# A change to a kernel

A Trainium2 kernel in raw Bass. Each change is traced through the code before it is run; then its result is given, and at the end why.

## The inputs

The reference program's inputs, by name, type and shape:

~~~text
x: float32 [4, 512, 256]
cond_1024: float32 [4, 256]
ctx_1024: float32 [4, 1601, 256]
L0_xcond_w_ada: float32 [256, 2304]
L0_xcond_b_ada: float32 [2304]
L0_xcond_w_qkv: float32 [256, 768]
L0_xcond_b_qkv: float32 [768]
L0_xcond_w_so: float32 [256, 256]
L0_xcond_b_so: float32 [256]
L0_xcond_w_q: float32 [256, 256]
L0_xcond_b_q: float32 [256]
L0_xcond_w_kv: float32 [256, 512]
L0_xcond_b_kv: float32 [512]
L0_xcond_w_co: float32 [256, 256]
L0_xcond_b_co: float32 [256]
L0_xcond_w_m1: float32 [256, 2048]
L0_xcond_b_m1: float32 [2048]
L0_xcond_w_m2: float32 [1024, 256]
L0_xcond_b_m2: float32 [256]
~~~

## The kernel

This version passes the check below. Parts that the changes do not touch are left out, as marked.

~~~python
from contextlib import ExitStack
import concourse.bass as bass
from concourse import mybir
F32 = mybir.dt.float32
BF16 = mybir.dt.bfloat16
ALU = mybir.AluOpType
ACT = mybir.ActivationFunctionType
AX_X = mybir.AxisListType.X
P = 128
HEADS = 16
HD = 16
TOPK = 16
SHIFT = 64
COMBO = 6
PARTS = 3
KROWS = COMBO * HD
BROWS = KROWS + PARTS
LOWEST = -3.4028234663852886e38
BIG = 2.0 ** 100
EPS = 1e-6
def build(nc, x, cond, ctx, w_ada, b_ada, w_qkv, b_qkv, w_so, b_so, w_q, b_q, w_kv, b_kv,
          w_co, b_co, w_m1, b_m1, w_m2, b_m2, out):
    B, L, C = x.shape
    LC = ctx.shape[1]
    HID = w_m2.shape[0]
    KC = C // P
    NT = L // P
    NK = -(-LC // P)
    KLAST = LC - (NK - 1) * P
    U = B * HEADS
    PAIRS = U // 2
    NMOD = w_ada.shape[1] // P
    QSCALE = float(HD) ** -0.5
    HC = HID // P
    with ExitStack() as top:
        used = {}
        def unique(name):
            used[name] = used.get(name, 0) + 1
            return name if used[name] == 1 else f"{name}_{used[name]}"
        def sbuf(stack, name, shape, dt=F32):
            return stack.enter_context(nc.sbuf_tensor(unique(name), shape, dt))
        def psum(stack, name, shape, dt=F32):
            return stack.enter_context(nc.psum_tensor(unique(name), shape, dt))
        fresh = []
        def sem(stack, name):
            fresh.append(stack.enter_context(nc.semaphore(unique(name))))
            return fresh[-1]
        def set_to_one(eng):
            for s in fresh:
                eng.sem_inc(s, 1)
            fresh.clear()
        s_begun = top.enter_context(nc.semaphore("s_begun"))
        def at(count):
            return count + 1
        s_held = top.enter_context(nc.semaphore("s_held"))
        qs_d = nc.dram_tensor("qs_d", [U * HD, COMBO, L], BF16)
        ks_d = nc.dram_tensor("ks_d", [U * HD, COMBO, L], BF16)
        vs_d = nc.dram_tensor("vs_d", [U, P, NT * HD], F32)
        qc_d = nc.dram_tensor("qc_d", [U * HD, COMBO, L], BF16)
        kc_d = nc.dram_tensor("kc_d", [U * HD, COMBO, LC], BF16)
        vc_d = nc.dram_tensor("vc_d", [U, P, NK * HD], F32)
        os_d = nc.dram_tensor("os_d", [2, U * HD, L], F32)
        oc_d = nc.dram_tensor("oc_d", [2, 2, U * HD, L], F32)
        xs = sbuf(top, "xs", [P, B, NT, C])
        ident = sbuf(top, "ident", [P, P])
        identb = sbuf(top, "identb", [P, P], BF16)
        negbig = sbuf(top, "negbig", [P, P], BF16)
        ones = sbuf(top, "ones", [P, P])
        modT = sbuf(top, "modT", [P, NMOD, B])
        gate = sbuf(top, "gate", [P, 3, B, C])
        mhalf = sbuf(top, "mhalf", [P, NT])
        GT = 512 // P
        NG = -(-NK // GT)
        def column(v):
            return v.rearrange("(n p) -> p n", p=P)
        def row(v):
            return v.rearrange("(o n) -> o n", o=1)
        def load_context(sp, b, cs, s_c):
            cb = ctx[bass.ds(b, 1), :, :].rearrange("o r c -> (o r) c")
            sp.dma_start(cs[:, 0:NK - 1, :],
                         cb[0:(NK - 1) * P, :].rearrange("(t p) c -> p t c", p=P)).then_inc(s_c, 16)
            sp.dma_start(cs[0:KLAST, NK - 1, :], cb[(NK - 1) * P:LC, :]).then_inc(s_c, 16)
        early = top.enter_context(ExitStack())
        wqkv = sbuf(early, "wqkv", [P, KC, 3 * C])
        wkv = sbuf(early, "wkv", [P, KC, 2 * C])
        bqk = sbuf(early, "bqk", [P, 2 * KC])
        bk = sbuf(early, "bk", [P, KC])
        bvs = sbuf(early, "bvs", [1, C])
        bvc = sbuf(early, "bvc", [1, C])
        cs = sbuf(early, "cs", [P, NK, C])
# ... lines 91 to 104 stand in the diff
            @block.sync
            def _(sp):
                set_to_one(sp)
# ... lines 108 to 115 stand in the diff
                    sp.dma_start(xs[:, b, 0:NT - 1, :],
                                 x[b, SHIFT:L - SHIFT, :].rearrange("(t p) c -> p t c", p=P)).then_inc(s_x, 16)
                    sp.dma_start(xs[0:SHIFT, b, NT - 1, :], x[b, L - SHIFT:L, :]).then_inc(s_x, 16)
                    sp.dma_start(xs[SHIFT:P, b, NT - 1, :], x[b, 0:SHIFT, :]).then_inc(s_x, 16)
                load_context(sp, 0, cs, s_c)
                sp.dma_start(wkv[:, :, :], w_kv.rearrange("(k p) n -> p k n", p=P)).then_inc(s_we, 16)
                sp.dma_start(bk[:, :], column(b_kv[0:C]), allow_slow_non_contiguous=True).then_inc(s_we, 16)
                sp.dma_start(bvc[:, :], row(b_kv[C:2 * C])).then_inc(s_we, 16)
                sp.dma_start(wqkv[:, :, :], w_qkv.rearrange("(k p) n -> p k n", p=P)).then_inc(s_we, 16)
                sp.dma_start(bqk[:, :], column(b_qkv[0:2 * C]), allow_slow_non_contiguous=True).then_inc(s_we, 16)
                sp.dma_start(bvs[:, :], row(b_qkv[2 * C:3 * C])).then_inc(s_we, 16)
                sp.wait_ge(s_x, at(48 * B))
            @block.gpsimd
            def _(pool):
                nc.gpsimd.memset(ident[:, :], 0.0).then_inc(s_id, 1)
                nc.gpsimd.memset(mhalf[:, :], -0.5)
                pool.wait_ge(s_id, at(1))
                nc.gpsimd.affine_select(out=ident[:, :], in_=ident[:, :], compare_op=ALU.not_equal,
                                        fill=1.0, base=0, pattern=[[-1, P]],
                                        channel_multiplier=1).then_inc(s_id, 1)
                pool.wait_ge(s_id, at(2))
                nc.gpsimd.tensor_copy(identb[:, :], ident[:, :]).then_inc(s_id, 1)
# ... lines 138 to 158 stand in the diff
                for n in range(3 * B):
                    dve.wait_ge(s_g, at(n + 1))
                    nc.vector.tensor_copy(gate[:, n // B, n % B, :], psG[n % 2][:, 0:C]).then_inc(s_gc, 1)
# ... lines 162 to 183 stand in the diff
            t["mv"] = sbuf(s, "mv", [P, NT, 2])
            t["ve"] = sbuf(s, "ve", [P, NT])
            t["rs"] = sbuf(s, "rs", [P, NT])
            t["xn"] = sbuf(s, "xn", [P, NT, C])
            t["hT"] = sbuf(s, "hT", [P, KC, L])
            t["psX"] = [psum(s, f"psX{k}", [P, L]) for k in range(KC)]
            for n in ("stats", "aggr", "var", "rstd", "xnorm", "turned", "hready"):
                t[n] = sem(s, "s_" + n)
            return t
        def norm_vector(dve, t, b, added=None, n=None):
            for w in range(NT):
                if added is not None:
                    dve.wait_ge(added, at(n + w + 1))
                    dve.sem_inc(s_held, 1)
                nc.vector.bn_stats(t["st"][:, w, :], xs[:, b, w, :]).then_inc(t["stats"], 1)
            for w in range(NT):
                dve.wait_ge(t["stats"], at(NT * b + w + 1))
                dve.sem_inc(s_held, 1)
                nc.vector.bn_aggr(t["mv"][:, w, :], t["st"][:, w, :]).then_inc(t["aggr"], 1)
            dve.wait_ge(t["rstd"], at(b + 1))
            dve.wait_ge(t["turned"], at(KC * NT * b))
            for w in range(NT):
                nc.vector.tensor_scalar(t["xn"][:, w, :], xs[:, b, w, :], t["mv"][:, w, 0:1],
                                        t["rs"][:, w:w + 1], ALU.subtract, ALU.mult).then_inc(t["xnorm"], 1)
        def norm_pool(pool, t, b):
            pool.wait_ge(t["aggr"], at(NT * (b + 1)))
            pool.wait_ge(t["xnorm"], at(NT * b))
            pool.sem_inc(s_held, 1)
            nc.gpsimd.tensor_scalar(t["ve"][:, :], t["mv"][:, :, 1], EPS, None, ALU.add).then_inc(t["var"], 1)
            pool.wait_ge(t["var"], at(b + 1))
            nc.gpsimd.tensor_tensor(t["rs"][:, :], t["ve"][:, :], mhalf[:, :], ALU.pow).then_inc(t["rstd"], 1)
        def norm_tensor(pe, t, b):
            pe.wait_ge(t["hready"], at(KC * b))
            for w in range(NT):
                pe.wait_ge(t["xnorm"], at(NT * b + w + 1))
                for k in range(KC):
                    nc.tensor.transpose(t["psX"][k][:, w * P:(w + 1) * P], t["xn"][:, w, k * P:(k + 1) * P],
                                        ident[:, :]).then_inc(t["turned"], 1)
        def norm_scalar(act, t, b, which, used, uses):
            act.wait_ge(t["turned"], at(KC * NT * (b + 1)))
            act.wait_ge(used, at(uses * b))
            for k in range(KC):
                nc.scalar.activation(t["hT"][:, k, :], t["psX"][k][:, :], ACT.Identity,
                                     bias=modT[:, (3 * which) * KC + k, bass.ds(b, 1)],
                                     scale=modT[:, (3 * which + 1) * KC + k, bass.ds(b, 1)]).then_inc(t["hready"], 1)
        def split_buffers(s):
            t = {"psP": [psum(s, f"psP{k}", [P, L]) for k in range(2)],
                 "T": [sbuf(s, f"T{k}", [P, L]) for k in range(2)],
                 "R": [sbuf(s, f"R{k}", [P, L]) for k in range(2)],
                 "Pt": [sbuf(s, f"Pt{k}", [P, PARTS, L], BF16) for k in range(2)]}
            for n in ("prod", "biased", "part1", "rest", "part2", "part3"):
                t[n] = sem(s, "s_" + n)
            t["parted"] = [sem(s, f"s_parted{k}") for k in range(2)]
            return t
        def split_tensor(pe, t, b, J, j, n, lhs, rhs):
            pe.wait_ge(t["biased"], at(J * b if j < 2 else J * b + j - 1))
            for k in range(KC):
                mm = nc.tensor.matmul(t["psP"][j % 2][:, 0:n], lhs(k), rhs(k), start=(k == 0), stop=(k == KC - 1))
            mm.then_inc(t["prod"], 1)
        def split_scalar(act, t, b, J, j, n, bias, scale):
            act.wait_ge(t["prod"], at(J * b + j + 1))
            act.wait_ge(t["rest"], at(J * b if j < 2 else J * b + j - 1))
            nc.scalar.activation(t["T"][j % 2][:, 0:n], t["psP"][j % 2][:, 0:n], ACT.Identity,
                                 bias=bias, scale=scale).then_inc(t["biased"], 1)
        def split_vector(dve, t, b, J, j, n, up):
            T, R, Pt = t["T"][j % 2], t["R"][j % 2], t["Pt"][j % 2]
            first = 0 if up else PARTS - 1
            g = J * b + j
            dve.wait_ge(t["biased"], at(g + 1))
            dve.wait_ge(t["parted"][j % 2], at(16 * PARTS * (J // 2 * b + j // 2)))
            nc.vector.tensor_copy(Pt[:, first, 0:n], T[:, 0:n]).then_inc(t["part1"], 1)
            dve.wait_ge(t["part1"], at(g + 1))
            dve.wait_ge(t["part3"], at(J * b if j < 2 else g - 1))
            nc.vector.tensor_tensor(R[:, 0:n], T[:, 0:n], Pt[:, first, 0:n], ALU.subtract).then_inc(t["rest"], 1)
            dve.wait_ge(t["rest"], at(g + 1))
            nc.vector.tensor_copy(Pt[:, 1, 0:n], R[:, 0:n]).then_inc(t["part2"], 1)
        def split_pool(pool, t, b, J, j, n, up):
            R, Pt = t["R"][j % 2], t["Pt"][j % 2]
            last = PARTS - 1 if up else 0
            pool.wait_ge(t["part2"], at(J * b + j + 1))
            nc.gpsimd.tensor_tensor(Pt[:, last, 0:n], R[:, 0:n], Pt[:, 1, 0:n], ALU.subtract).then_inc(t["part3"], 1)
        def split_sync(sp, t, b, J, j, n, dram, chunk, c0, up):
            sp.wait_ge(t["part3"], at(J * b + j + 1))
            sp.sem_inc(s_held, 1)
            for c, m in ((0, 3), (3, 2), (5, 1)):
                a = 0 if up else PARTS - m
                sp.dma_start(dram[bass.ds(b * C + chunk * P, P), c:c + m, c0:c0 + n],
                             t["Pt"][j % 2][:, a:a + m, 0:n]).then_inc(t["parted"][j % 2], 16)
        def add_buffers(s):
            t = {"psV": [psum(s, f"psV{k}", [P, 512]) for k in range(2)],
                 "tmp": [sbuf(s, f"tmp{k}", [P, C]) for k in range(2)]}
            for n in ("summed", "gated", "added"):
                t[n] = sem(s, "s_" + n)
            return t
        def add_tensor(pe, t, n, y, bias, lhs, rhs, chunks, first=False):
            if not first:
                pe.wait_ge(t["gated"], at(n - 1))
            ps = t["psV"][y][:, 0:C]
            nc.tensor.matmul(ps, ones[0:1, :], bias, start=True, stop=False)
            for k in range(chunks):
                mm = nc.tensor.matmul(ps, lhs(k), rhs(k), start=False, stop=(k == chunks - 1))
            mm.then_inc(t["summed"], 1)
        def add_vector(dve, t, n, y, b, w, which, first=False):
# ... lines 287 to 289 left out
            nc.vector.tensor_tensor(t["tmp"][y][:, :], t["psV"][y][:, 0:C],
                                    gate[:, which, bass.ds(b, 1), :], ALU.mult).then_inc(t["gated"], 1)
            dve.wait_ge(t["gated"], at(n + 1))
            xt = xs[:, b, w, :]
            nc.vector.tensor_tensor(xt, xt, t["tmp"][y][:, :], ALU.add).then_inc(t["added"], 1)
        def divide_buffers(s):
            t = {n: sbuf(s, n, [P, KC, L]) for n in ("oU", "oL", "oR", "oT")}
            for n in ("fetched", "inverted", "divided"):
                t[n] = sem(s, "s_" + n)
            return t
        def divide_sync(sp, t, b, dram):
            sp.wait_ge(t["divided"], at(b))
            for z, dst in enumerate((t["oU"], t["oL"])):
                sp.dma_start(dst[:, :, :], dram[z, bass.ds(b * C, C), :].rearrange("(k p) l -> p k l", p=P)
                             ).then_inc(t["fetched"], 16)
        def divide_vector(dve, t, b, k):
# ... lines 306 to 308 left out
            if k == KC - 1:
                dve.wait_ge(t["inverted"], at(KC * (b + 1)))
                nc.vector.tensor_tensor(t["oT"][:, :, :], t["oU"][:, :, :], t["oR"][:, :, :], ALU.mult
# ... lines 312 to 314 left out
        with ExitStack() as s:
# ... lines 316 to 322 left out
            psV = [psum(s, f"psV{k}", [P, 512]) for k in range(2)]
            s_bs, s_z, s_v, s_vc, s_vcd, s_vsd = (
                sem(s, n) for n in ("s_bs", "s_z", "s_v", "s_vc", "s_vcd", "s_vsd"))
            s_turned, s_ct = (sem(s, n) for n in ("s_cturned", "s_ct"))
# ... lines 327 to 330 left out
            rows = [min(P, LC - kt * P) for kt in range(NK)]
# ... lines 332 to 377 left out
            def _(dve):
# ... lines 379 to 396 left out
                nc.vector.tensor_scalar(bqks[:, 0:KC], bqk[:, 0:KC], QSCALE, None, ALU.mult).then_inc(s_bs, 1)
# ... lines 398 to 401 left out
            def _(act):
# ... lines 403 to 406 left out
                with act.Fori(0, B) as b:
                    for j in range(JC):
# ... lines 409 to 411 left out
                        for kt in beside(j):
                            act.wait_ge(s_v, at(NV * b + kt + 1))
                            nc.scalar.copy(vhc[0:rows[kt], :, kt, :],
                                           head_major(psV[kt % 2][0:rows[kt], 0:C])).then_inc(s_vc, 1)
                        if j == JC - 3:
                            norm_scalar(act, t, b, 0, s_v, NV)
                    for j in range(JC, J):
# ... lines 419 to 422 left out
                        for m in beside(j):
                            act.wait_ge(s_v, at(NV * b + m + 1))
                            nc.scalar.copy(vhs[:, :, m - NK, :], head_major(psV[m % 2][:, 0:C])).then_inc(s_vc, 1)
            @block.tensor
            def _(pe):
                pe.wait_ge(s_begun, 1)
                def context_transposes(b, start):
# ... lines 430 to 432 left out
                    for g in range(NG):
                        for k in range(KC):
                            pe.wait_ge(s_ct, at(JC * b if g == 0 else JC * b + KC * (g - 1) + k + 1))
                            for kt in range(g * GT, min(NK, (g + 1) * GT)):
                                r = rows[kt]
                                tr = nc.tensor.transpose(psX[k][:, (kt - g * GT) * P:(kt - g * GT) * P + r],
                                                         cs[0:r, kt, k * P:(k + 1) * P], ident[0:r, 0:r])
                            tr.then_inc(s_turned, 1)
                def values(b, m, r, bias, lhs, rhs):
                    pe.wait_ge(s_vc, at(NV * b if m < 2 else NV * b + m - 1))
                    nc.tensor.matmul(psV[m % 2][0:r, 0:C], ones[0:1, 0:r], bias, start=True, stop=False)
                    for k in range(KC):
                        mm = nc.tensor.matmul(psV[m % 2][0:r, 0:C], lhs(k), rhs(k), start=False, stop=(k == KC - 1))
                    mm.then_inc(s_v, 1)
                def body(b, more):
                    for j in range(JC):
# ... lines 449 to 452 left out
                        for kt in beside(j):
                            values(b, kt, rows[kt], bvc[:, :], lambda k: cT[:, k, kt * P:kt * P + rows[kt]],
                                   lambda k: wkv[:, k, C:2 * C])
# ... lines 456 to 460 left out
                    for j in range(JC, J):
# ... lines 462 to 465 left out
                        values(b, NK + w, P, bvs[:, :], lambda k: t["hT"][:, k, w * P:(w + 1) * P],
                               lambda k: wqkv[:, k, 2 * C:3 * C])
# ... lines 468 to 472 left out
        def parts_of_minus(pool, s_chain, n0, m, nm, r1, mp):
            for n in range(5):
                pool.wait_ge(s_chain, at(n0 + n))
                if n == 0:
                    pool.sem_inc(s_held, 1)
                    ins = nc.gpsimd.tensor_scalar(nm, m, -1.0, None, ALU.mult)
# ... lines 479 to 497 left out
        with ExitStack() as s:
            G = 4
# ... lines 500 to 502 left out
            Q = [sbuf(s, f"Q{k}", [P, G * L], BF16) for k in range(NS)]
            K = [sbuf(s, f"K{k}", [P, G * L], BF16) for k in range(NS)]
            V = [sbuf(s, f"V{k}", [P, G, NT * HD]) for k in range(NS)]
            VO = [sbuf(s, f"VO{k}", [P, G * NT, 4 * HD]) for k in range(NS)]
# ... lines 507 to 512 left out
            psS = [psum(s, f"psS{y}", [P, L]) for y in range(2)]
            psT = psum(s, "psT", [P, G * L], BF16)
            psB = [psum(s, f"psB{y}", [P, L]) for y in range(2)]
            psO = [psum(s, f"psO{y}", [P, L]) for y in range(2)]
            s_ld = [sem(s, f"s_ld{k}") for k in range(NS)]
            s_st = [sem(s, f"s_st{r}") for r in range(G // 2)]
            (s_set, s_vo, s_sc, s_mx, s_chain, s_mt, s_qb, s_b, s_e, s_pv, s_ol) = (
                sem(s, n) for n in ("s_set", "s_vo", "s_sc", "s_mx", "s_chain", "s_mt", "s_qb", "s_b", "s_e",
# ... lines 521 to 529 left out
            def _(sp):
                set_to_one(sp)
                def load(g, k):
                    rows = bass.ds(g * (G * HD), G * HD)
                    for dst, src in ((K[k], ks_d), (Q[k], qs_d)):
                        sp.dma_start(dst[0:KROWS, :].rearrange("r (u l) -> r u l", l=L),
                                     src[rows, :, :].rearrange("(u d) c l -> (d c) u l", d=HD)).then_inc(s_ld[k], 16)
# ... lines 537 to 599 left out
            def _(act):
                def body(g, k, i, left):
                    for j in range(G):
# ... lines 603 to 606 left out
                        if j % 2:
# ... lines 608 to 610 left out
                            nc.scalar.copy(OL[r][:, :], psO[r][0:4 * HD, :]).then_inc(s_ol, 1)
                groups(act, body)
            @block.tensor
            def _(pe):
                def scores(g, i, y, j):
# ... lines 616 to 618 left out
                    for w in range(NT):
                        c = slice(j * L + w * P, j * L + (w + 1) * P)
                        mm = nc.tensor.matmul(psS[j % 2][:, w * P:(w + 1) * P], Q[y][0:KROWS, c], K[y][0:KROWS, c],
                                              start=True, stop=True)
                    mm.then_inc(s_sc, 1)
                def maxima(g, y):
                    pe.wait_ge(s_chain, at(5 * (g + 1)))
                    for w in range(G * NT):
                        tr = nc.tensor.transpose(psT[0:PARTS, w * P:(w + 1) * P], mp[y % 2][:, w, :], identb[:, :])
                    tr.then_inc(s_mt, 1)
                def shifted(g, y, j):
# ... lines 630 to 633 left out
                    for w in range(NT):
                        c = slice(j * L + w * P, j * L + (w + 1) * P)
                        mm = nc.tensor.matmul(psB[j % 2][:, w * P:(w + 1) * P], K[y][0:BROWS, c], Q[y][0:BROWS, c],
                                              start=True, stop=True)
                    mm.then_inc(s_b, 1)
                def product(g, y, j):
# ... lines 640 to 645 left out
                    for w in range(NT):
                        mm = nc.tensor.matmul(psO[j // 2][0:4 * HD, w * P:(w + 1) * P], VO[y][:, j * NT + w, :],
# ... lines 648 to 650 left out
                    mm.then_inc(s_pv, 1)
# ... lines 652 to 668 left out
        def cross_attention():
# ... lines 670 to 680 left out
            rows = [min(P, LC - kt * P) for kt in range(NK)]
            with ExitStack() as s:
                Q = [sbuf(s, f"Q{k}", [P, L], BF16) for k in range(NS)]
                K = [sbuf(s, f"K{k}", [P, LC], BF16) for k in range(NS)]
                V = [sbuf(s, f"V{k}", [P, NK, HD]) for k in range(NS)]
                VO = [sbuf(s, f"VO{k}", [P, NK, 2 * HD]) for k in range(NS)]
# ... lines 687 to 704 left out
                N = [[sbuf(s, f"N{r}_{w}", [P, LCE], BF16) for w in range(NT)] for r in range(2)]
                psS = psum(s, "psS", [P, 4 * 512])
                psT = psum(s, "psT", [P, 1024], BF16)
                psB = [psum(s, f"psB{k}", [P, 512]) for k in range(2)]
                psO = psum(s, "psO", [P, 512])
                s_ld = [sem(s, f"s_ld{k}") for k in range(NS)]
                s_st = [sem(s, f"s_st{y}") for y in range(2)]
                (s_set, s_vo, s_sc, s_ev, s_pick, s_own, s_runs, s_top, s_most, s_ok, s_redo, s_chain, s_mt, s_qb, s_b, s_e, s_pv,
                 s_ol) = (sem(s, n) for n in (
# ... lines 714 to 727 left out
                def _(sp):
# ... lines 729 to 758 left out
                    sp.dma_start(bm1[:, :], column(b_m1), allow_slow_non_contiguous=True).then_inc(s_wl, 16)
# ... lines 760 to 765 left out
                def _(pool):
# ... lines 767 to 776 left out
                    def front(u, k):
# ... lines 778 to 782 left out
                        nc.gpsimd.tensor_tensor(both[:, :], cnt[r][:, :, 0], cnt[r][:, :, 1], ALU.add
                                                ).then_inc(s_chain, 1)
                        pool.wait_ge(s_chain, at(8 * u + 1))
                        nc.gpsimd.tensor_tensor(half[:, :], both[:, 0:2], both[:, 2:4], ALU.add).then_inc(s_chain, 1)
                        pool.wait_ge(s_chain, at(8 * u + 2))
                        nc.gpsimd.tensor_tensor(mp[r][:, 0, 0:1], half[:, 0:1], half[:, 1:2], ALU.add
# ... lines 789 to 811 left out
                def _(dve):
# ... lines 813 to 831 left out
                    def choice(u, r, w, part):
# ... lines 833 to 847 left out
                        else:
                            dve.wait_ge(s_top, at(FT * n + 3))
                            dve.sem_inc(s_held, 1)
                            nc.vector.tensor_scalar(reach[:, :, :], cands[w][:, :, :], b[:, 7:8], 0.0, ALU.is_ge,
                                                    ALU.add, accum_out=cnt[r][:, w, 0:1]).then_inc(s_top, 1)
                            nc.vector.tensor_scalar(reach8[:, :], cands[w][:, :, 7], b[:, 7:8], 0.0, ALU.is_ge,
                                                    ALU.add, accum_out=cnt[r][:, w, 1:2]).then_inc(s_top, 1)
# ... lines 855 to 916 left out
                def _(act):
                    def copy_scores(u, r, w):
                        act.wait_ge(s_sc, at(NT * u + w + 1))
                        nc.scalar.copy(S[r][w][:, 0:LC], psS[:, 0:LC]).then_inc(s_ev, 1)
                    def exps(u, k, tiles):
                        for kt in tiles:
                            act.wait_ge(s_pv, at(NK * u if k == 0 and kt < NW else NK * u + kt - NW + 1))
                            act.wait_ge(s_b, at(NK * u + kt + 1))
                            nc.scalar.activation(W[0:rows[kt], (k * NK + kt) % NW, :], psB[kt % 2][0:rows[kt], :],
                                                 ACT.Exp).then_inc(s_e, 1)
                    def rows_into_q(u, k):
                        act.wait_ge(s_mt, at(u + 1))
                        nc.scalar.copy(Q[k][KROWS:CROWS, :], psT[0:1 + PARTS, 0:L]).then_inc(s_qb, 1)
                    def step(u, k, i, left):
# ... lines 931 to 939 left out
                        if k % 2:
# ... lines 941 to 943 left out
                            nc.scalar.copy(OL[y][:, :], psO[:, :]).then_inc(s_ol, 1)
# ... lines 945 to 951 left out
                def _(pe):
                    def scores(u, w, k, i):
# ... lines 954 to 956 left out
                        for c in range(0, LC, 512):
                            n = min(512, LC - c)
                            mm = nc.tensor.matmul(psS[:, c:c + n], Q[k][0:KROWS, w * P:(w + 1) * P],
                                                  K[k][0:KROWS, c:c + n], start=True, stop=True)
                        mm.then_inc(s_sc, 1)
                    def maxima(u, r):
                        pe.wait_ge(s_chain, at(8 * (u + 1)))
                        for w in range(NT):
                            tr = nc.tensor.transpose(psT[0:1 + PARTS, w * P:(w + 1) * P], mp[r][:, w, :],
                                                     identb[:, :])
                        tr.then_inc(s_mt, 1)
                    def shifted(u, k, kt):
                        r, m = k % 2, rows[kt]
# ... lines 970 to 972 left out
                        for w in range(NT):
                            mm = nc.tensor.matmul(psB[kt % 2][0:m, w * P:(w + 1) * P], N[r][w][:, kt * P:kt * P + m],
                                                  negbig[:, :], start=False, stop=True,
                                                  skip_group_check=True)
                        mm.then_inc(s_b, 1)
                    def product(u, k, kt):
                        r, m = k % 2, rows[kt]
# ... lines 980 to 1012 left out
        with ExitStack() as s:
# ... lines 1014 to 1016 left out
            wso = sbuf(s, "wso", [P, KC, C])
            bso = sbuf(s, "bso", [1, C])
            wq = sbuf(s, "wq", [P, KC, C])
            bq = sbuf(s, "bq", [P, KC])
            bqs = sbuf(s, "bqs", [P, KC])
            s_w, s_bs = (sem(s, n) for n in ("s_w", "s_bs"))
# ... lines 1023 to 1025 left out
            def _(sp):
                set_to_one(sp)
                sp.sem_inc(s_begun, 1)
                sp.dma_start(wso[:, :, :], w_so.rearrange("(k p) n -> p k n", p=P)).then_inc(s_w, 16)
                sp.dma_start(bso[:, :], row(b_so)).then_inc(s_w, 16)
                sp.dma_start(wq[:, :, :], w_q.rearrange("(k p) n -> p k n", p=P)).then_inc(s_w, 16)
                sp.dma_start(bq[:, :], column(b_q), allow_slow_non_contiguous=True).then_inc(s_w, 16)
# ... lines 1033 to 1053 left out
            def _(dve):
                dve.wait_ge(s_begun, 2)
                dve.wait_ge(s_w, at(64))
                nc.vector.tensor_scalar(bqs[:, :], bq[:, :], QSCALE, None, ALU.mult).then_inc(s_bs, 1)
# ... lines 1058 to 1082 left out
            def _(pe):
                pe.wait_ge(s_begun, 2)
                pe.wait_ge(s_w, at(64))
# ... lines 1086 to 1102 left out
        wco = sbuf(top, "wco", [P, KC, C])
        bco = sbuf(top, "bco", [1, C])
        wm1 = sbuf(top, "wm1", [P, KC, 2 * HID])
        bm1 = sbuf(top, "bm1", [P, 2 * HC])
        wm2 = sbuf(top, "wm2", [P, HC, C])
        bm2 = sbuf(top, "bm2", [1, C])
        s_wl = sem(top, "s_wl")
        odd = [sbuf(top, f"odd{z}", [P, KC, L]) for z in range(2)]
        s_odd = sem(top, "s_odd")
        def fetch_both(sp, b):
            sp.wait_ge(o["divided"], at(B + b))
            sp.sem_inc(s_held, 1)
            for z in range(2):
                for a, dst in enumerate(((o["oU"], o["oL"])[z], odd[z])):
                    sp.dma_start(dst[:, :, :], oc_d[a, z, bass.ds(b * C, C), :]
                                 .rearrange("(k p) l -> p k l", p=P)).then_inc(s_odd, 16)
        def add_parts(pool, b):
            pool.wait_ge(s_odd, at(16 * 4 * (b + 1)))
            pool.sem_inc(s_held, 1)
            for even, z in ((o["oU"], 0), (o["oL"], 1)):
                nc.gpsimd.tensor_tensor(even[:, :, :], even[:, :, :], odd[z][:, :, :], ALU.add
                                        ).then_inc(o["fetched"], 16)
        cross_attention()
        with ExitStack() as s:
# ... lines 1127 to 1130 left out
            psA = [psum(s, f"psA{k}", [P, L]) for k in range(2)]
            psU = [psum(s, f"psU{k}", [P, L]) for k in range(2)]
            s_u, s_sa, s_gl, s_out = (sem(s, n) for n in ("s_u", "s_sa", "s_gl", "s_out"))
# ... lines 1134 to 1165 left out
            def _(dve):
# ... lines 1167 to 1171 left out
                def glu(b, j):
                    n = HC * b + j
                    dve.wait_ge(s_sa, at(n + 1))
                    nc.vector.scalar_tensor_tensor(out=uT[:, j, :], in0=psU[j % 2][:, :],
                                                   scalar=bm1[:, HC + j:HC + j + 1], in1=SA[j % 2][:, :],
                                                   op0=ALU.add, op1=ALU.mult).then_inc(s_gl, 1)
# ... lines 1178 to 1212 left out
            def _(pe):
# ... lines 1214 to 1219 left out
                def up(b, j):
                    pe.wait_ge(s_gl, at(HC * b if j < 2 else HC * b + j - 1))
                    for ps, c in ((psA, j * P), (psU, HID + j * P)):
                        for k in range(KC):
                            mm = nc.tensor.matmul(ps[j % 2][:, :], wm1[:, k, c:c + P], t["hT"][:, k, :],
                                                  start=(k == 0), stop=(k == KC - 1))
                    mm.then_inc(s_u, 1)
# ... lines 1227 to 1267 left out
~~~

## The check

Each version is built for the chip and then run in the instruction-level simulator with its race detector on. The run must end, and the outputs must be finite and agree with the reference within bounds. A version can fail by a data race, a semaphore race, a deadlock, NaN or inf, wrong values, a read of memory that it has not written, or a refusal by the build. The simulator fills memory that was never written with NaN and refuses most reads of bytes that still belong to an earlier tile.

## Change 1, to the kernel above

~~~diff
--- before.py
+++ after.py
@@ -91,14 +91,18 @@
         s_we, s_c = (sem(early, n) for n in ("s_we", "s_c"))
         with ExitStack() as s:
             wa = sbuf(s, "wa", [P, KC, NMOD * P])
-            bac = sbuf(s, "bac", [P, NMOD])
             bar = sbuf(s, "bar", [1, NMOD * P])
             condT = sbuf(s, "condT", [P, KC, B])
             sl = sbuf(s, "sl", [P, KC, B])
-            slb = sbuf(s, "slb", [P, KC, B, P])
+            rows = sbuf(s, "rows", [B, NMOD * P])
+            sel = sbuf(s, "sel", [B, B, P])
+            NR = -(-NMOD * P // 512)
+            wide = [min(512, NMOD * P - n * 512) for n in range(NR)]
+            columns = [n for n in range(NMOD) if n // KC % 3 != 2]
+            psR = [psum(s, f"psR{k}", [B, 512]) for k in range(2)]
             psM = psum(s, "psM", [P, 512 // B, B])
             psG = [psum(s, f"psG{k}", [P, 512]) for k in range(2)]
-            s_x, s_w, s_sl, s_slb = (sem(s, n) for n in ("s_x", "s_w", "s_sl", "s_slb"))
+            s_x, s_w, s_sl, s_sel, s_r, s_rc = (sem(s, n) for n in ("s_x", "s_w", "s_sl", "s_sel", "s_r", "s_rc"))
             s_one, s_id, s_m, s_mc, s_g, s_gc = (sem(s, n) for n in
                                                  ("s_one", "s_id", "s_m", "s_mc", "s_g", "s_gc"))
             block = s.enter_context(nc.Block())
@@ -108,8 +112,6 @@
                 for k in range(KC):
                     sp.dma_start(condT[:, k, :], cond[:, k * P:(k + 1) * P].rearrange("b p -> p b"),
                                  allow_slow_non_contiguous=True).then_inc(s_w, 16)
-                sp.dma_start(bac[:, :], b_ada.rearrange("(n p) -> p n", p=P),
-                             allow_slow_non_contiguous=True).then_inc(s_w, 16)
                 sp.dma_start(bar[:, :], b_ada.rearrange("(o n) -> o n", o=1)).then_inc(s_w, 16)
                 sp.dma_start(wa[:, :, :], w_ada.rearrange("(k p) n -> p k n", p=P)).then_inc(s_w, 16)
                 for b in range(B):
@@ -138,21 +140,24 @@
                 nc.gpsimd.tensor_scalar(negbig[:, :], ident[:, :], -BIG, None, ALU.mult).then_inc(s_id, 1)
             @block.scalar
             def _(act):
-                act.wait_ge(s_w, at(16 * (KC + 3)))
+                act.wait_ge(s_w, at(16 * (KC + 2)))
                 nc.scalar.activation(sl[:, :, :], condT[:, :, :], ACT.Silu).then_inc(s_sl, 1)
+                for n in range(NR):
+                    act.wait_ge(s_r, at(n + 1))
+                    nc.scalar.copy(rows[:, n * 512:n * 512 + wide[n]], psR[n % 2][:, 0:wide[n]]).then_inc(s_rc, 1)
             @block.vector
             def _(dve):
                 nc.vector.memset(ones[:, :], 1.0).then_inc(s_one, 1)
-                dve.wait_ge(s_sl, at(1))
                 dve.wait_ge(s_one, at(1))
-                for k in range(KC):
-                    for b in range(B):
-                        nc.vector.tensor_scalar(slb[:, k, b, :], ones[:, :], sl[:, k, b:b + 1], None,
-                                                ALU.mult).then_inc(s_slb, 1)
+                dve.wait_ge(s_id, at(2))
+                for b in range(B):
+                    nc.vector.tensor_scalar(sel[:, b, :], ones[0:B, :], ident[0:B, b:b + 1], None, ALU.mult
+                                            ).then_inc(s_sel, 1)
                 dve.wait_ge(s_m, at(1))
-                for b in range(B):
-                    nc.vector.tensor_tensor(modT[:, :, b], psM[:, 0:NMOD, b], bac[:, :], ALU.add).then_inc(s_mc, 1)
-                dve.wait_ge(s_mc, at(B))
+                for g in range(3):
+                    nc.vector.tensor_copy(modT[:, 3 * g * KC:(3 * g + 2) * KC, :],
+                                          psM[:, 3 * g * KC:(3 * g + 2) * KC, :]).then_inc(s_mc, 1)
+                dve.wait_ge(s_mc, at(3))
                 for part in (1, 4, 7):
                     m = modT[:, part * KC:(part + 1) * KC, :]
                     nc.vector.tensor_scalar(m, m, 1.0, None, ALU.add).then_inc(s_mc, 1)
@@ -162,22 +167,28 @@
             @block.tensor
             def _(pe):
                 pe.wait_ge(s_sl, at(1))
-                for n in range(NMOD):
+                pe.wait_ge(s_one, at(1))
+                for n in range(NR):
+                    if n >= 2:
+                        pe.wait_ge(s_rc, at(n - 1))
+                    ps, cols = psR[n % 2][:, 0:wide[n]], slice(n * 512, n * 512 + wide[n])
+                    nc.tensor.matmul(ps, ones[0:1, 0:B], bar[:, cols], start=True, stop=False)
                     for k in range(KC):
-                        mm = nc.tensor.matmul(psM[:, n, :], wa[:, k, n * P:(n + 1) * P], sl[:, k, :],
-                                              start=(k == 0), stop=(k == KC - 1))
-                mm.then_inc(s_m, 1)
-                pe.wait_ge(s_slb, at(KC * B))
+                        mm = nc.tensor.matmul(ps, sl[:, k, :], wa[:, k, cols], start=False, stop=(k == KC - 1))
+                    mm.then_inc(s_r, 1)
+                pe.wait_ge(s_rc, at(NR))
+                pe.wait_ge(s_id, at(2))
+                for n in columns:
+                    tr = nc.tensor.transpose(psM[:, n, :], rows[:, n * P:(n + 1) * P], ident[0:B, 0:B])
+                tr.then_inc(s_m, 1)
+                pe.wait_ge(s_sel, at(B))
                 for n in range(3 * B):
                     g, b = n // B, n % B
                     cols = slice((3 * g + 2) * C, (3 * g + 3) * C)
                     if n >= 2:
                         pe.wait_ge(s_gc, at(n - 1))
-                    nc.tensor.matmul(psG[n % 2][:, 0:C], ones[0:1, :], bar[:, cols], start=True, stop=False)
-                    for k in range(KC):
-                        mm = nc.tensor.matmul(psG[n % 2][:, 0:C], slb[:, k, b, :], wa[:, k, cols],
-                                              start=False, stop=(k == KC - 1))
-                    mm.then_inc(s_g, 1)
+                    nc.tensor.matmul(psG[n % 2][:, 0:C], sel[:, b, :], rows[:, cols], start=True, stop=True
+                                     ).then_inc(s_g, 1)
         def norm_buffers(s):
             t = {}
             t["st"] = sbuf(s, "st", [P, NT, 6])
~~~

### Trace

1. Hunks in the diff's order.
 a. Allocation: `bac` and `slb` go. `rows` [B, NMOD*P], `sel` [B, B, P], lists `wide` and `columns`, and PSUM `psR` (two tensors [B,512]) come. Semaphore `s_slb` becomes `s_sel`; `s_r` and `s_rc` are added.
 b. Sync queue: the `bac` load on `s_w` goes.
 c. Scalar: the `s_w` threshold goes from KC+3 to KC+2 loads; a loop of NR copies from `psR` to `rows` is added.
 d. Vector: `slb` products give way to `sel`; the biased add into `modT` becomes three copies of `psM`; the `s_mc` wait changes from B to 3.
 e. Tensor: row matmuls into `psR`, transposes of `rows` into `psM`, one matmul per gate into `psG`.

2. Sizes. HEADS*HD = 16*16 gives C = 256, so KC = 2. Parts 0 to 8 of `modT` (three groups of three) give NMOD = 18 and NMOD*P = 2304. NR = 5, `wide` = 512, 512, 512, 512, 256. `columns` drops n with n//2 % 3 == 2, that is 4, 5, 10, 11, 16, 17; it keeps 12 entries. B is x.shape[0], 4 here. SBUF changes by 9216 + 512*B - 1024*B - 72 bytes per partition, at most about 9 KiB, inside a scope that closes; growth is small. PSUM: `psR` 2 banks, `psM` 1, `psG` 2, five of eight. `psR` tensors are 2048 bytes per partition each, one bank.

3. Is the `s_w` count right? The queue issues KC loads of `condT`, one of `bar`, one of `wa`: 2+1+1 = 4 loads, 64, plus the 1 from `set_to_one`. `act.wait_ge(s_w, at(16 * (KC + 2)))` waits for 65. All four loads must be complete, so partial DMA increments cannot meet it. The threshold matches the removal.

4. Who orders the tensor engine behind `wa` and `bar`? It waits for `s_sl` at(1) = 2, raised by the Silu that is issued after the 65. That covers `wa`, `bar` and `sl`. `ones` is covered by `pe.wait_ge(s_one, at(1))`. The vector engine loses its `s_sl` wait, but it no longer reads `sl` or `bac`; closed.

5. Row matmuls. Output `psR[n%2][:, 0:wide[n]]` is [B, 512]; `ones[0:1, 0:B]` against `bar[:, cols]` gives [B, 512] of bias; `sl[:, k, :]` is a [128, B] stationary and `wa[:, k, cols]` a [128, 512] moving operand. 512 fp32 columns fill exactly one bank, and the Trainium skill's TensorE page gives 512 as the moving limit for every dtype. start=True on the bias, then two accumulating matmuls, the last with stop; one group at a time in a bank. The result is `bar + silu(cond) @ wa`, as the former code formed by parts.

6. Slot reuse in `psR`. n = 0 and 1 go without a wait. n = 2 waits `s_rc` at(1): copy 0 has read `psR[0]`. n = 3 waits at(2): copy 1. n = 4 waits at(3): copy 2 read `psR[0]`. The copy n waits `s_r` at(n+1), raised by the last matmul of group n; matmuls complete in program order per that page. While scalar reads one bank the tensor engine writes the other. Could copy 4 read stale columns? It takes 0:256, exactly what group 4 wrote. No bank conflict and no unwritten read.

7. `rows` columns 0 to 2303 are filled by five disjoint copies, last 2048:2304. `pe.wait_ge(s_rc, at(NR))` = 6 needs all five and the initial one. Scalar is strict FIFO, so count and copy agree. Every later read of `rows` is after it.

8. Does `s_id` at(2) mean a finished identity? Pool's memset raises one; Pool itself waits for 2 before `affine_select`, and for 3 before the `identb` copy that would raise it again. So 3 can be reached only by sync's one, the memset and the select. Later increments come only after that, and later Pool instructions only read `ident`. No other increment can stand in; closed for both new waiters.

9. `sel`. `ones[0:B, :]` times scalar `ident[0:B, b:b+1]` gives row p equal to 1 where p == b, otherwise 0, written to `sel[:, b, :]`. The wait for `s_one` at(1) covers the same-engine read of `ones`, which a vector queue alone would not. All inputs start at partition 0 in SBUF. B increments are made and `pe.wait_ge(s_sel, at(B))` takes them all.

10. Transposes. `rows[:, n*P:(n+1)*P]` is [B, 128], `ident[0:B, 0:B]` its identity, output `psM[:, n, :]` [128, B], fp32 throughout. That gives psM[p, n, b] = rows[b, n*128+p], the layout `modT` needs. A transpose may clear the bank's written bits, but nothing accumulates in `psM`. The inc rides on the last of 12, n = 15, and earlier ones complete before it.

11. Does the vector engine read a `psM` column that is not written? Copies for g = 0, 1, 2 take 0:4, 6:10 and 12:16; `columns` is 0-3, 6-9, 12-15. Same sets. `s_mc` reaches three increments plus one, matching at(3), before the in-place +1 on parts 1, 4, 7 (columns 2:4, 8:10, 14:16).

12. Parts 2, 5, 8 of `modT` now stay unwritten. Who reads them? The printed reader `norm_scalar` takes `3 * which` and `3 * which + 1` only, and the gates come from `gate`. No printed reader of those columns exists; left-out lines cannot be judged.

13. Gates. `sel[:, b, :]` [B,128] stationary and `rows[:, cols]` [B,256] moving give out[p, c] = rows[b, c], bias included already, so no second bias is needed. With g = 0 cols are 512:768, with g = 2 they are 2048:2304. n >= 2 keeps waiting `s_gc` at(n-1), and the copies wait `s_g` at(n+1), one increment per n. Zero times the other finite rows adds zero.

14. Cycle check. Vector: memset, `s_one`, `s_id`, `sel`, then `s_m`. Tensor: `s_sl`, `s_one`, `s_r`/`s_rc` with scalar, `s_id`, transposes raising `s_m`, then `s_sel`. `sel` is made before the vector's `s_m` wait. Pool waits only on itself. No cycle. The new semaphores are created before the block, so `set_to_one` covers them.

15. Name `rows` is rebound later as a list of counts. Could the first block pick that up? `s_w` is likewise created in this block and rebound at the late `s_w, s_bs` line; a late lookup would make this block use that semaphore, whose waits count other loads. So the bodies are traced in their own scope. The later `rows` is assigned before its uses; closed.

16. Weighing: no fault found. The riskiest new access is the tensor engine's read of `rows` written by scalar, closed by `pe.wait_ge(s_rc, at(NR))`; next is the partial fill of `psM`, closed by the equal column sets. What remains is left-out readers of `modT`. The forecast is a pass.

Verdict before the run: it passes the check (chance of passing: 91 in 100).

### Result

The version passed the check.

## Why change 1 passed

A near version failed with a data race:

~~~text
RaceCondition: Single-core race (core 0)
READ(ident) without proper synchronization with prior op WRITE(ident) which is Pool instruction #8, but this READ is only synchronized with Pool instructions through #4.
Prior Instruction I-96 :  PL TensorScalarAffineSelect out=[dt.float32@ident_set:[[128, 128], [1, 128]]] in=[R[Pool_val_1065353216_97], dt.float32@ident_set:[[128, 128], [1, 128]]] base=0 pattern=[[-1, 128]] channel_multiplier=1 compare_op=AluOpType.not_equal fill_value=nan  update:S[s_id]++1
[cut]
~~~

From that version to this one:

~~~diff
--- before.py
+++ after.py
@@ -178,4 +178,5 @@
                     mm.then_inc(s_r, 1)
                 pe.wait_ge(s_rc, at(NR))
+                pe.wait_ge(s_id, at(2))
                 for n in columns:
                     tr = nc.tensor.transpose(psM[:, n, :], rows[:, n * P:(n + 1) * P], ident[0:B, 0:B])
~~~

The easiest place to break was the first block's tensor queue, which now reads `ident` in `nc.tensor.transpose(psM[:, n, :], rows[:, n * P:(n + 1) * P], ident[0:B, 0:B])`. Before the change, the printed tensor code of that block did not read `ident`.

`pe.wait_ge(s_id, at(2))` stands before the transposes and asks for 3. Sync's `set_to_one`, the memset and `affine_select` give one each. Pool's own `pool.wait_ge(s_id, at(2))` holds back the next increment, so 3 means that the select is complete.

The near version differs by that line alone. Its message reports READ(ident) against Pool's `TensorScalarAffineSelect`, Pool instruction #8, with the reader ordered only through #4. The visible message does not name the reader; it is likely the transpose. `pe.wait_ge(s_rc, at(NR))` orders the row copies, and neither they nor the row matmuls read `ident`. The `sel` chain does depend on `s_id`, but `pe.wait_ge(s_sel, at(B))` comes after the transposes.

The rule, from the message and the code: a read on another engine in the same block, with no barrier between, needs a wait that reaches the last write. The rest also holds: `psM` is copied only in the columns that `columns` fills, 0:4, 6:10 and 12:16.

On a chip. No chip run of this version is shown, and a pass in the simulator leaves that open.

The trace in hindsight. Step 8 decided it: it counts `s_id` to 3 and closes both new waiters. Step 16 ranked the read of `rows` as riskiest; the near run failed on `ident` instead.

Step 14 is false in "Pool waits only on itself": `pool.wait_ge(s_id, at(1))` needs 2, the memset gives 1, and sync's `set_to_one` gives the other. Sync does that first, so there is still no cycle.

Step 15 rested on inference about when the block bodies are traced, and step 12 left hidden readers of `modT` open. The pass settles both for the simulator.

To carry over. When a change makes an engine read a constant that another engine builds in several writes, check that a wait before the first read counts up to the last of those writes; a later wait on a product of that constant comes too late.
